# A change to a kernel

A Trainium2 kernel in raw Bass. Each change is traced through the code before it is run; then its result is given, and at the end why.

## The inputs

From the reference program:

~~~python
kernel_name = 'mk_flamingo_gated_d1_seqx_r8_4bc8f0'
~~~

The reference program's inputs, by name, type and shape:

~~~text
x: float32 [32, 64, 512]
ctx_4096: float32 [32, 64, 512]
g_xattn: float32 [1]
g_ffn: float32 [1]
L0_xattn_Wq: float32 [512, 64]
L0_xattn_Wk: float32 [512, 64]
L0_xattn_Wv: float32 [512, 64]
L0_xattn_Wo: float32 [64, 512]
L0_xattn_bo: float32 [64]
L0_xattn_g: float32 [1, 64, 1]
L0_ffn_gate_qweight: int32 [64, 1376]
L0_ffn_gate_scales: float16 [4, 1376]
L0_ffn_gate_zeros: int32 [4, 172]
L0_ffn_up_qweight: int32 [64, 1376]
L0_ffn_up_scales: float16 [4, 1376]
L0_ffn_up_zeros: int32 [4, 172]
L0_ffn_down_qweight: int32 [172, 512]
L0_ffn_down_scales: float16 [11, 512]
L0_ffn_down_zeros: int32 [11, 64]
~~~

## The kernel

This version passes the check below. Parts that the changes do not touch are left out, as marked.

~~~python
from contextlib import ExitStack
import concourse.bass as bass
from concourse import mybir
F32, F32R, BF16, F16, I32 = (mybir.dt.float32, mybir.dt.float32r, mybir.dt.bfloat16, mybir.dt.float16,
                             mybir.dt.int32)
ALU = mybir.AluOpType
ACT = mybir.ActivationFunctionType
AX = mybir.AxisListType
P = 128
BATCH, C, N = 32, 64, 512
HEADS, DH = 8, 64
O = HEADS * DH
OT = O // P
NT = N // P
PAIRS = BATCH // 2
EPS = 1e-5
INTER, GROUP, PACK = 1376, 128, 8
GH = N // GROUP
IT = (INTER + P - 1) // P
ROWS = BATCH * C
CHUNK = 512
CHUNKS = ROWS // CHUNK
TPC = CHUNK // P
XSCALE = 256.0
CONSTS_MADE = 26
WEIGHT_DMAS = 12
def width(it):
    return min(P, INTER - it * P)
# ... lines 29 to 31 left out
        ins = pool.tensor_tensor(out, a, b, op)
# ... lines 33 to 45 left out
def attention(nc, x, ctx, g_xattn, wq, wk, wv, wo, bo, g, xall, stats2):
    with ExitStack() as st:
        def sb(name, shape, dt=F32):
            return st.enter_context(nc.sbuf_tensor(name, shape, dt))
        def sem(name):
            return st.enter_context(nc.semaphore(name))
# ... lines 52 to 68 left out
        bo_col, gate_col, g_col, tanh_col = (sb(n, [P, 1]) for n in ("bo_col", "gate_col", "g_col", "tanh_col"))
# ... lines 70 to 102 left out
        bank = [st.enter_context(nc.psum_tensor(f"bank{i}", [P, 512], F32)) for i in range(8)]
# ... lines 104 to 131 left out
        def masks_made(eng):
            eng.wait_ge(consts_made, CONSTS_MADE)
        @block.sync
        def _(sp):
            def load(p, half, par):
                sp.dma_start(xall[:, p, :], x_rows[p]).then_inc(loaded[par], 16)
                sp.dma_start(ctx_raw[:, par, :], ctx_rows[p]).then_inc(loaded[par], 16)
            def row(ap):
                return ap.rearrange("(c one) -> c one", one=1)
            for w, dst in ((wq, wq_sb), (wk, wk_sb), (wv, wv_sb)):
                for twice in range(2):
                    sp.dma_start(dst[:, :, twice, :], w.rearrange("(t p) c -> p t c", p=P)).then_inc(weights_in, 16)
            sp.dma_start(wo_sb[:, :], wo).then_inc(weights_in, 16)
            load(0, 0, 0)
            load(1, 0, 1)
            for b in range(2):
                half = slice(b * C, (b + 1) * C)
                sp.dma_start(bo_col[half, :], row(bo)).then_inc(weights_in, 16)
                sp.dma_start(g_col[half, :], g.rearrange("one c two -> (one c) two")).then_inc(weights_in, 16)
            sp.dma_start(tanh_col[:, :], row(g_xattn).to_broadcast([P, 1])).then_inc(weights_in, 16)
            def step(p, i, par, project, combine, residual):
                if residual:
                    r2 = p - 2
                    sp.wait_ge(ss_evac, r2 + 1)
                    sp.dma_start(ss_sq[:, :],
                                 ss_rows[0:2, :].rearrange("b (k m) -> b k m", m=8)).then_inc(ss_spread, 16)
                    sp.wait_ge(rn_ready, 2 * r2 + 2)
                    for part in range(2):
                        sp.dma_start(rn_rows[2 * part:2 * part + 2, :].bitcast(F32).rearrange("b (k m) -> b k m", m=8),
                                     rn_parts[:, part, :].bitcast(F32)).then_inc(rn_gathered, 16)
                if combine:
                    r = p - 1
                    sp.wait_ge(d_evac, r + 1)
                    for grp in range(4):
                        sp.dma_start(den_sq[32 * grp:32 * grp + 32, :],
                                     den[32 * grp:32 * grp + 4, :].rearrange("h (k m) -> h k m", m=C)
                                     ).then_inc(den_spread, 16)
                if combine:
                    sp.wait_ge(rden_ready, r + 1)
                    for part in range(2):
                        sp.dma_start(rden_rows[16 * part:16 * part + 16, :].bitcast(F32).rearrange("r (k m) -> r k m", m=C),
                                     rden_parts[:, part, :].bitcast(F32)).then_inc(rden_gathered, 16)
            def step_and_load(p, i, par, project, combine, residual):
                step(p, i, par, project, combine, residual)
                sp.wait_ge(ct_mm, p + 1)
                load(p + 2, i + 1, par)
            step_and_load(0, 0, 0, True, False, False)
            step_and_load(1, 0, 1, True, True, False)
            with sp.Fori(1, PAIRS // 2 - 1) as i:
                step_and_load(2 * i, i, 0, True, True, True)
                step_and_load(2 * i + 1, i, 1, True, True, True)
            step(PAIRS - 2, 0, 0, True, True, True)
            step(PAIRS - 1, 0, 1, True, True, True)
            step(PAIRS, 0, 0, False, True, True)
            step(PAIRS + 1, 0, 1, False, False, True)
        @block.gpsimd
        def _(pool):
            made = [0]
            def then(ins):
                made[0] += 1
                ins.then_inc(consts_made, 1)
                pool.wait_ge(consts_made, made[0])
            then(pool.memset(ident[:, :], 0.0))
            then(pool.memset(head_of_row[:, :, :], 0.0))
            then(pool.memset(head_sum[:, :, :], 0.0))
            then(pool.memset(foldT[:, :, :, :], 0.0))
            then(pool.memset(batch_sum[:, :], 0.0))
            then(pool.memset(minus_half[:, :], -0.5))
            then(pool.memset(ones[:, :], 1.0))
            then(pool.memset(inv_counts[:, 0:1], 0.5))
            then(pool.memset(inv_counts[:, 1:2], 1.0 / N))
            then(pool.memset(half_eps[:, 0:1], 0.5))
            then(pool.memset(half_eps[:, 1:2], EPS))
            then(pool.memset(qmax_rows[:, :].bitcast(F32), 0.0))
            then(pool.memset(rden_rows[:, :].bitcast(F32), 0.0))
            then(pool.memset(rn_rows[:, :].bitcast(F32), 0.0))
            then(pool.memset(batch_of_row[:, :], 0.0))
            then(pool.affine_select(out=ident[:, :], in_=ident[:, :], compare_op=ALU.not_equal, fill=1.0, base=0,
                                    pattern=[[-1, P]], channel_multiplier=1))
            rows = head_of_row[:, :, :].rearrange("r bt (e d) -> r bt e d", e=2)
            for part in range(2):
                then(pool.affine_select(out=rows, in_=rows, compare_op=ALU.not_equal, fill=1.0, base=-16 * part,
                                        pattern=[[-2, 2 * OT], [-1, 2], [0, DH]], channel_multiplier=1))
            rows = batch_of_row[:, :].rearrange("r (b c) -> r b c", b=2)
            for part in range(2):
                then(pool.affine_select(out=rows, in_=rows, compare_op=ALU.not_equal, fill=1.0, base=-2 * part,
                                        pattern=[[-1, 2], [0, C]], channel_multiplier=1))
            for e in range(2):
                half = slice(e * DH, (e + 1) * DH)
                for tt in range(2):
                    then(pool.memset(head_sum[half, tt, :].rearrange("o (m f) -> o m f", f=4)[:, :, 2 * tt + e],
                                     float(DH) ** 0.5))
                then(pool.memset(batch_sum[half, :].rearrange("o (m f) -> o m f", f=2)[:, :, e], 1.0))
            assert made[0] == CONSTS_MADE
            def layernorm(p):
                pool.wait_ge(ln_stats, p + 1)
                moments(pool, stats[:, :], ln_work[:, :], inv_counts[:, :], half_eps[:, :], minus_half[:, 0:1], pool_step, 7 * p).then_inc(rstd_ready, 1)
            def inverse_norm(r):
                pool.wait_ge(ss_bounded, r + 1)
                pool.tensor_tensor(rn_sq[:, :], ss_max[:, :], minus_half[:, :], ALU.pow).then_inc(norm_step, 1)
                pool.wait_ge(norm_step, r + 1)
                pool.tensor_tensor(rn_parts[:, 0, :], rn_sq[:, :], ones[:, :], ALU.mult).then_inc(rn_ready, 1)
                pool.wait_ge(rn_ready, 2 * r + 1)
                pool.tensor_tensor(rn_parts[:, 1, :], rn_sq[:, :], rn_parts[:, 0, :].bitcast(F32),
                                   ALU.subtract).then_inc(rn_ready, 1)
            pool.wait_ge(consts_made, made[0])
            layernorm(0)
            layernorm(1)
            layernorm(2)
            with pool.Fori(2, PAIRS - 1) as p:
                inverse_norm(p - 2)
                layernorm(p + 1)
            inverse_norm(PAIRS - 3)
            inverse_norm(PAIRS - 2)
            inverse_norm(PAIRS - 1)
        def k_slot(b, t):
            return b * OT + t
        @block.scalar
        def _(act):
            act.wait_ge(weights_T, 1)
            act.activation(wqT_hi[:, :], bank[0][:, :], ACT.Copy).then_inc(wT_hi_ready, 1)
            act.wait_ge(weights_T, 2)
            act.activation(wkT_hi[:, :], bank[1][:, :], ACT.Copy, scale=-1.0).then_inc(wT_hi_ready, 1)
            act.wait_ge(weights_T, 3)
            act.activation(woT[:, :, :].rearrange("p t c -> p (t c)"), bank[2][:, 0:OT * C], ACT.Copy).then_inc(wT_ready, 1)
            act.wait_ge(consts_made, CONSTS_MADE)
            act.activation(spread[:, :, :], head_of_row[:, :, :], ACT.Copy).then_inc(wT_ready, 1)
            act.activation(spread_batch[:, :], batch_of_row[:, :], ACT.Copy).then_inc(wT_ready, 1)
            act.activation(minus_spread[:, :, :], head_of_row[:, :, :], ACT.Copy, scale=-1.0).then_inc(wT_ready, 1)
            act.wait_ge(fold_mm, 1)
            for b in range(2):
                rows = slice(b * C, (b + 1) * C)
                for e in range(2):
                    act.activation(foldT[rows, b, e::2, :], bank[3 + e][rows, :].rearrange("c (h d) -> c h d", d=C)[:, e::2, :],
                                   ACT.Copy).then_inc(fold_ready, 1)
            act.wait_ge(weights_in, 16 * WEIGHT_DMAS)
            act.activation(tanh_col[:, :], tanh_col[:, :], ACT.Tanh).then_inc(gate_parts, 1)
            def ctx_high(p, half, par):
                act.wait_ge(loaded[par], 32 * (half + 1))
                for b in range(2):
                    rows = slice(b * C, (b + 1) * C)
                    act.activation(cs[rows, b, :], ctx_raw[rows, par, :], ACT.Copy).then_inc(c_hi, 1)
            def x_high(p, par):
                act.wait_ge(xn_ready, p + 1)
                for b in range(2):
                    rows = slice(b * C, (b + 1) * C)
                    act.activation(xs[rows, par, b, :], xn[rows, :], ACT.Copy).then_inc(x_hi, 1)
            ctx_high(0, 0, 0)
            x_high(0, 0)
            def step(p, i, par, project, combine, residual, last=False):
                r = p - 1
                def k_exps(b):
                    for t in range(OT):
# ... lines 285 to 290 left out
                        act.activation(ek[:, b, t, :], k_ring[t % 2][:, :], ACT.Exp, bias=kneg[:, k_slot(b, t):k_slot(b, t) + 1],
                                       scale=-1.0, accum_out=ksum[:, k_slot(b, t):k_slot(b, t) + 1]).then_inc(k_exp, 1)
                first = isinstance(p, int) and p == 0
                if project:
                    k_exps(0)
                if combine:
                    act.wait_ge(d_mm, r + 1)
                    act.activation(den[:, :], small[0][:, :], ACT.Copy).then_inc(d_evac, 1)
                if project:
                    k_exps(1)
                if combine:
                    act.wait_ge(a_mm, r + 1)
                    act.activation(kctxT[:, :], small[1][:, :], ACT.Copy).then_inc(a_evac, 1)
                if project:
                    act.wait_ge(qmaxT_mm, p + 1)
                    act.activation(qmax_rows[0:16, :], small[0][0:16, :], ACT.Copy).then_inc(qmaxT_evac, 1)
                    if not last:
                        act.wait_ge(k_mm, 8 * p + 8)
                        ctx_high(p + 1, i + par, 1 - par)
                    for b in range(2):
                        for t in range(NT):
                            act.wait_ge(kt_mm, 8 * p + 4 * b + t + 1)
                            act.activation(ekT[:, b, t, :], act_ring[t % 2][:, :], ACT.Copy).then_inc(kt_evac, 1)
                        if b == 1 and not last:
                            x_high(p + 1, 1 - par)
# ... lines 316 to 318 left out
                    act.wait_ge(ct_mm, p + 1)
                    act.activation(ctxT[:, :, :].rearrange("n t c -> n (t c)"), small[0][:, :], ACT.Copy).then_inc(ct_evac, 1)
                if combine:
                    act.wait_ge(f_mm, r + 1)
# ... lines 323 to 326 left out
                    act.wait_ge(ss_mm, r + 1)
                    act.activation(ss_rows[:, :], small[0][0:32, :], ACT.Copy).then_inc(ss_evac, 1)
            step(0, 0, 0, True, False, False)
            step(1, 0, 1, True, True, False)
# ... lines 331 to 337 left out
        def _(pe):
# ... lines 339 to 355 left out
            pe.wait_ge(fold_ready, 4)
            def step(p, i, par, project, combine, residual):
                r = p - 1
                first = isinstance(p, int) and p == 0
                qpar = 1 - par
                def t_and_k(b):
                    for t in range(4):
# ... lines 363 to 378 left out
                        pe.matmul(k_ring[t % 2][:, :], wkT_lo[:, t * P:(t + 1) * P], cs[:, b, :],
                                  start=False, stop=True).then_inc(k_mm, 1)
                def denominators():
                    pe.wait_ge(q_exp, 8 * r + 8)
# ... lines 383 to 402 left out
                def q_max_rows():
# ... lines 404 to 409 left out
                    last.then_inc(qmaxT_mm, 1)
                def act_ring_free(kind, b, t):
                    if t >= 2:
                        pe.wait_ge(kt_evac if kind == "kt" else q_exp, 8 * p + 4 * b + t - 1)
                    elif kind == "q":
                        pe.wait_ge(kt_evac, 8 * p + 4 * b + t + 3)
# ... lines 416 to 457 left out
                def ctx_transposed():
                    pe.wait_ge(loaded[par], 32 * (i + 1))
                    pe.wait_ge(qmaxT_evac, p + 1)
                    for t in range(NT):
                        last = pe.transpose(small[0][:, t * P:(t + 1) * P], ctx_raw[:, par, t * P:(t + 1) * P], ident[:, :])
                    last.then_inc(ct_mm, 1)
# ... lines 464 to 528 left out
        def _(dve):
            for n, (ps, hi, lo, sign) in enumerate(((bank[0], wqT_hi, wqT_lo, 1.0), (bank[1], wkT_hi, wkT_lo, -1.0))):
                dve.wait_ge(wT_hi_ready, n + 1)
                dve.scalar_tensor_tensor(out=lo[:, :], in0=ps[:, :], scalar=sign, in1=hi[:, :].bitcast(F32), op0=ALU.mult,
                                         op1=ALU.subtract).then_inc(wT_lo_ready, 1)
            dve.wait_ge(gate_parts, 1)
            dve.tensor_scalar(gate_col[:, :], g_col[:, :], tanh_col[:, 0:1], float(C) ** 0.5, ALU.mult,
                              ALU.mult).then_inc(gate_parts, 1)
            dve.wait_ge(gate_parts, 2)
            def layernorm_stats(p, half, par):
                masks_made(dve)
                dve.wait_ge(loaded[par], 32 * (half + 1))
                if not (isinstance(p, int) and p == 0):
                    dve.wait_ge(rstd_ready, p)
                dve.bn_stats(stats[:, :], xall[:, p, :]).then_inc(ln_stats, 1)
            def layernorm_apply(p):
                dve.wait_ge(rstd_ready, p + 1)
                dve.tensor_scalar(xn[:, :], xall[:, p, :], ln_work[:, 0:1], ln_work[:, 7:8], ALU.subtract,
                                  ALU.mult).then_inc(xn_ready, 1)
            def low_part(b, hi_ready, count, raw, split, lo_ready):
                rows, other = slice(b * C, (b + 1) * C), slice((1 - b) * C, (2 - b) * C)
                dve.wait_ge(hi_ready, count)
                dve.tensor_tensor(split[other], raw[rows], split[rows].bitcast(F32), ALU.subtract).then_inc(lo_ready, 1)
            def x_low(p, par):
                dve.wait_ge(xn_ready, p + 1)
                for b in range(2):
                    low_part(b, x_hi, 2 * p + b + 1, xn[:, :], xs[:, par, b, :], x_lo)
            def ctx_low(p, par):
                for b in range(2):
                    low_part(b, c_hi, 2 * p + b + 1, ctx_raw[:, par, :], cs[:, b, :], c_lo)
# ... lines 559 to 561 left out
            x_low(0, 0)
            def step(p, i, par, project, combine, residual, last=False):
                r, r2 = p - 1, p - 2
                def maxima(b):
# ... lines 566 to 573 left out
                def normalise(b):
                    for t in range(OT):
                        n = 8 * r + 4 * b + t
                        dve.wait_ge(b_mm, n + 1)
                        e = eq[:, 1 - par, b, t, :]
                        dve.tensor_tensor(e, e, dve_ring[t % 2][:, :], ALU.mult).then_inc(q_norm, 1)
                if project:
                    maxima(0)
                if residual:
                    dve.wait_ge(ss_spread, 16 * (r2 + 1))
                    dve.tensor_scalar(ss_max[:, :], ss_sq[:, :], 1e-24, None, ALU.max).then_inc(ss_bounded, 1)
                if project:
                    if not last:
                        layernorm_stats(p + 1, i + par, 1 - par)
                    maxima(1)
                if combine:
# ... lines 590 to 596 left out
                    dve.tensor_tensor(rden_parts[:, 1, :], rden[:, :], rden_parts[:, 0, :].bitcast(F32),
                                      ALU.subtract).then_inc(rden_ready, 1)
                if project and not last:
                    layernorm_apply(p + 1)
                    ctx_low(p + 1, 1 - par)
                if combine:
                    dve.wait_ge(m_mm, r + 1)
                    dve.wait_ge(kinv_ready, r + 1)
                    dve.tensor_tensor(fold[:, :, :], small[1][:, :].rearrange("o (s c) -> o s c", c=C),
                                      kinv[:, 1 - par, :].unsqueeze(2).to_broadcast([P, 2 * OT, C]),
                                      ALU.mult).then_inc(m_evac, 1)
                if combine:
                    normalise(0)
                if residual:
                    dve.wait_ge(rn_mm, r2 + 1)
                    dve.wait_ge(y_evac, 2 * (r2 + 1))
                    dve.tensor_tensor(yn[:, :], y0[:, :], small[1][:, :], ALU.mult).then_inc(yn_ready, 1)
                    dve.wait_ge(yn_ready, r2 + 1)
                    dve.scalar_tensor_tensor(out=xall[:, r2, :], in0=yn[:, :], scalar=gate_col[:, 0:1],
                                             in1=xall[:, r2, :], op0=ALU.mult, op1=ALU.add).then_inc(x1_done, 1)
                if residual:
                    masks_made(dve)
                    dve.wait_ge(x1_done, r2 + 1)
                    dve.bn_stats(stats2[:, r2, :], xall[:, r2, :]).then_inc(bn2_done, 1)
                if project and not last:
                    x_low(p + 1, 1 - par)
# ... lines 623 to 637 left out
def feed_forward(nc, xall, stats2, g_ffn, gate, up, down, out):
    with ExitStack() as st:
        def sb(name, shape, dt=F32):
            return st.enter_context(nc.sbuf_tensor(name, shape, dt))
        def sem(name):
            return st.enter_context(nc.semaphore(name))
# ... lines 644 to 650 left out
        ZW = 2 * INTER
# ... lines 652 to 657 left out
        scale_T = sb("scale_T", [P, IT, 2 * GH])
        ln_work = sb("ln_work2", [P, PAIRS, 8])
        rstd = sb("rstd2", [P, PAIRS])
        inv_counts, half_eps = sb("inv_counts2", [P, PAIRS, 2]), sb("half_eps2", [P, PAIRS, 2])
        xn = sb("xn2", [P, 2, N])
        xT_hi, xT_lo = sb("xT_hi", [P, GH, ROWS], F16), sb("xT_lo", [P, GH, ROWS], F16)
        tanh_col = sb("tanh_col2", [P, 1])
        acc = sb("acc", [P, 3, 2, CHUNK])
        s_rows = acc[0:2 * GH, :, :, :].rearrange("p a b c -> p (a b c)")[:, 0:INTER]
        sig = sb("sig", [P, CHUNK])
        act_gate = sb("act_gate", [P, CHUNK])
        inter = sb("inter", [P, 2, CHUNK])
        in_hi, in_lo = sb("in_hi", [P, 3, CHUNK], F32R), sb("in_lo", [P, 3, CHUNK], F32R)
        y16 = sb("y16", [P, TPC, N], F16)
        bank = [st.enter_context(nc.psum_tensor(f"ffn_bank{i}", [P, 512], F32)) for i in range(8)]
        y_bank = bank[0:4]
        gu_bank = bank[4:8]
        small_in, made, zero_in = sem("small_in"), sem("made"), [sem("zero_in0"), sem("zero_in1")]
        packed_in, d_scale_in = [sem("packed_in0"), sem("packed_in1")], [sem("d_scale_in0"), sem("d_scale_in1")]
        s_cast, sT_mm, sT_ready, tanh_ready = sem("s_cast"), sem("sT_mm"), sem("sT_ready"), sem("tanh_ready")
        zero_ready, nib, w_int, d_scaled, d_hi, d_lo = (
            sem(n) for n in ("zero_ready", "nib", "w_int", "d_scaled", "d_hi", "d_lo"))
        rstd_step, xn_ready, xT_mm, xT_hi_ready, xT_lo_ready = (
            sem(n) for n in ("rstd_step", "xn2_ready", "xT_mm", "xT_hi_ready", "xT_lo_ready"))
        gu_mm, s0_done, acc_done, sig_ready, gs_ready, inter_ready, in_hi_ready, in_lo_ready, down_mm = (
            sem(n) for n in ("gu_mm", "s0_done", "acc_done", "sig_ready", "gs_ready", "inter_ready", "in_hi_ready",
                             "in_lo_ready", "down_mm"))
        y16_ready, out_ready, stored = sem("y16_ready"), sem("out_ready"), sem("stored")
        zero_parts = [(0, 0, 2), (0, 2, 2), (1, 0, 2), (1, 2, 2), (2, 0, 4), (2, 4, 4), (2, 8, 3)]
        columns = (INTER, INTER, N)
        groups = [(m, k, n) for n, (m, first, count) in enumerate(zero_parts) for k in range(first, first + count)]
        matrices = (gate, up, down)
        block = st.enter_context(nc.Block())
        def rows_of(m, k):
            return width(k) if m == 2 else P
        @block.sync
        def _(sp):
            sp.dma_start(s_rows16[0:GH, :], gate[1]).then_inc(small_in, 16)
            sp.dma_start(s_rows16[GH:2 * GH, :], up[1]).then_inc(small_in, 16)
            sp.dma_start(tanh_col[:, :], g_ffn.rearrange("(c one) -> c one", one=1).to_broadcast([P, 1])).then_inc(small_in, 16)
            done = 0
            downs = 0
            for n, (m, first, count) in enumerate(zero_parts):
                words = columns[m] // PACK
                if n >= 2:
                    sp.wait_ge(zero_ready, n - 1)
                sp.dma_start(zero_packed[:, n % 2, 0:count * words],
                             matrices[m][2][first:first + count, :].rearrange("g w -> (g w)").partition_broadcast(P)
                             ).then_inc(zero_in[n % 2], 16)
                for k in range(first, first + count):
                    if done >= 2:
                        sp.wait_ge(w_int, done - 1)
                    rows = rows_of(m, k)
                    words_k = matrices[m][0][k * GROUP // PACK:(k * GROUP + rows) // PACK, :]
                    sp.dma_start(packed[0:rows, done % 2, 0:columns[m]],
                                 words_k.unsqueeze(1).to_broadcast([rows // PACK, PACK, columns[m]])
                                 ).then_inc(packed_in[done % 2], 16)
                    if m == 2:
                        if downs >= 2:
                            sp.wait_ge(d_scaled, downs - 1)
                        sp.dma_start(d_scale[:, downs % 2, :],
                                     down[1][k:k + 1, :].rearrange("g w -> (g w)").partition_broadcast(P)
                                     ).then_inc(d_scale_in[downs % 2], 16)
                        downs += 1
                    done += 1
            out_rows = out.rearrange("(p two) c n -> p (two c) n", two=2)
            with sp.Fori(0, PAIRS) as tile:
                sp.wait_ge(out_ready, tile + 1)
                sp.dma_start(out_rows[tile], xall[:, tile, :]).then_inc(stored, 16)
            sp.wait_ge(stored, 16 * PAIRS)
        @block.gpsimd
        def _(pool):
            pool.memset(ident[:, :], 0.0).then_inc(made, 1)
            pool.memset(minus_half[:, :], -0.5).then_inc(made, 1)
            pool.iota(lane[:, :], [[0, 1]], base=0, channel_multiplier=4).then_inc(made, 1)
            pool.wait_ge(made, 3)
            pool.affine_select(out=ident[:, :], in_=ident[:, :], compare_op=ALU.not_equal, fill=1.0, base=0,
                               pattern=[[-1, P]], channel_multiplier=1).then_inc(made, 1)
            for col, (t, value) in enumerate(((inv_counts, 0.5), (inv_counts, 1.0 / N), (half_eps, 0.5), (half_eps, EPS))):
                pool.memset(t[:, :, col % 2], value).then_inc(made, 1)
            pool.wait_ge(made, 8)
            moments(pool, stats2[:, :, :], ln_work[:, :, :], inv_counts[:, :, :], half_eps[:, :, :], minus_half[:, :].unsqueeze(2), rstd_step,
                    0).then_inc(rstd_step, 1)
            pool.wait_ge(rstd_step, 8)
            pool.tensor_scalar(rstd[:, :], ln_work[:, :, 7], XSCALE, None, ALU.mult).then_inc(rstd_step, 1)
        @block.scalar
        def _(act):
            act.wait_ge(small_in, 48)
            act.activation(tanh_col[:, :], tanh_col[:, :], ACT.Tanh).then_inc(tanh_ready, 1)
            act.activation(s_rows, s_rows16[:, :], ACT.Copy, scale=1.0 / XSCALE).then_inc(s_cast, 1)
            act.wait_ge(sT_mm, 1)
            act.activation(scale_T[:, 0:IT - 1, :].rearrange("p i s -> p (i s)"), bank[4][:, 0:(IT - 1) * 8], ACT.Copy).then_inc(sT_ready, 1)
            act.activation(scale_T[0:width(IT - 1), IT - 1, :], bank[4][0:width(IT - 1), (IT - 1) * 8:IT * 8], ACT.Copy).then_inc(sT_ready, 1)
            for tile in range(PAIRS):
                act.wait_ge(xT_mm, tile + 1)
                act.activation(xT_hi[:, :, tile * P:(tile + 1) * P], bank[tile % 2][:, :].rearrange("k (g r) -> k g r", g=GH),
                               ACT.Copy).then_inc(xT_hi_ready, 1)
            for k in range(IT):
                act.wait_ge(d_scaled, k + 1)
                act.activation(wd_hi[0:width(k), k, :], d_w[0:width(k), k % 2, :], ACT.Copy).then_inc(d_hi, 1)
            def unit(j, it, first):
                n, w, buf = IT * j + it, width(it), it % 3
                for m in range(2):
                    act.wait_ge(gu_mm, 8 * n + 4 * m + 1)
                    if not (first and it < 2):
                        act.wait_ge(inter_ready, n - 1)
                    act.activation(acc[0:w, buf, m, :], gu_bank[0][0:w, :], ACT.Copy,
                                   scale=scale_T[0:w, it, 4 * m:4 * m + 1]).then_inc(s0_done, 1)
                act.wait_ge(acc_done, 6 * n + 3)
                if not (first and it == 0):
                    act.wait_ge(gs_ready, n)
                act.activation(sig[0:w, :], acc[0:w, buf, 0, :], ACT.Sigmoid).then_inc(sig_ready, 1)
                act.wait_ge(inter_ready, n + 1)
                if not (first and it < 2):
                    act.wait_ge(down_mm, n - 1)
                act.activation(in_hi[0:w, buf, :], inter[0:w, it % 2, :], ACT.Copy).then_inc(in_hi_ready, 1)
            def half_precision(j):
                act.wait_ge(down_mm, IT * j + IT)
                for t in range(TPC):
                    act.activation(y16[:, t, :], y_bank[t][:, :], ACT.Copy).then_inc(y16_ready, 1)
            def chunk(j, first):
                for it in range(IT):
                    unit(j, it, first)
                    if it == 0 and not first:
                        half_precision(j - 1)
                    if it == 2 and not first:
                        act.wait_ge(out_ready, TPC * j)
            chunk(0, True)
            with act.Fori(1, CHUNKS) as j:
                chunk(j, False)
            half_precision(CHUNKS - 1)
        @block.tensor
        def _(pe):
            pe.wait_ge(made, 4)
            pe.wait_ge(s_cast, 1)
            for it in range(IT):
                w = width(it)
                last = pe.transpose(bank[4][0:w, it * 8:(it + 1) * 8], s_rows[:, it * P:it * P + w], ident[0:8, 0:8])
            last.then_inc(sT_mm, 1)
            for tile in range(PAIRS):
                pe.wait_ge(xn_ready, tile + 1)
                if tile >= 2:
                    pe.wait_ge(xT_lo_ready, tile - 1)
                for g in range(GH):
                    last = pe.transpose(bank[tile % 2][:, g * P:(g + 1) * P], xn[:, tile % 2, g * P:(g + 1) * P], ident[:, :])
                last.then_inc(xT_mm, 1)
            pe.wait_ge(sT_ready, 2)
            pe.wait_ge(xT_lo_ready, PAIRS)
            pe.wait_ge(w_int, 2 * GH)
            def gate_up(j, it, job, first):
                n, w, (m, g) = IT * j + it, width(it), divmod(job, GH)
                if not (first and it == 0 and m == 0):
                    if g == 0:
                        pe.wait_ge(s0_done, 2 * n + m)
                    else:
                        pe.wait_ge(acc_done, 3 * (2 * n + m - 1) + g)
                lhsT = w_gu[:, m, g, it * P:it * P + w]
                rows = bass.ds(j * CHUNK, CHUNK)
                pe.matmul(gu_bank[g][0:w, :], lhsT, xT_hi[:, g, rows], start=True, stop=False)
                pe.matmul(gu_bank[g][0:w, :], lhsT, xT_lo[:, g, rows], start=False, stop=True).then_inc(gu_mm, 1)
            def down_product(j, it, k, first):
                n, w, buf = IT * j + it, width(it), it % 3
                kind, t = divmod(k, TPC)
                if k == 0:
                    pe.wait_ge(in_hi_ready, n + 1)
                    if first:
                        pe.wait_ge(d_lo, it + 1)
                    if it == 0 and not first:
                        pe.wait_ge(y16_ready, TPC * j)
                if kind == 2 and t == 0:
                    pe.wait_ge(in_lo_ready, n + 1)
                left = (in_hi, in_hi, in_lo)[kind][0:w, buf, t * P:(t + 1) * P]
                right = (wd_hi, wd_lo, wd_hi)[kind][0:w, it, :]
                ins = pe.matmul(y_bank[t][:, :], left, right, start=(it == 0 and kind == 0), stop=(it == IT - 1 and kind == 2))
                if k == 11:
                    ins.then_inc(down_mm, 1)
            def chunk(j, first):
                for it in range(IT):
                    before = None if first and it == 0 else (j, it - 1, first) if it else (j - 1, IT - 1, first)
                    k = 0
                    for job in range(8):
                        gate_up(j, it, job, first)
                        while before and k < 12 * (job + 1) // 8:
                            down_product(before[0], before[1], k, before[2])
                            k += 1
            chunk(0, True)
            with pe.Fori(1, CHUNKS) as j:
                chunk(j, False)
            for k in range(12):
                down_product(CHUNKS - 1, IT - 1, k, False)
        @block.vector
        def _(dve):
            dve.wait_ge(made, 4)
            dve.tensor_scalar(nibble[:, :], lane[:, :], 31, None, ALU.bitwise_and).then_inc(nib, 1)
            dve.wait_ge(rstd_step, 9)
            for tile in range(PAIRS):
                if tile >= 2:
                    dve.wait_ge(xT_mm, tile - 1)
                dve.tensor_scalar(xn[:, tile % 2, :], xall[:, tile, :], ln_work[:, tile, 0:1], rstd[:, tile:tile + 1],
                                  ALU.subtract, ALU.mult).then_inc(xn_ready, 1)
                dve.wait_ge(xT_hi_ready, tile + 1)
                cols = slice(tile * P, (tile + 1) * P)
                dve.tensor_tensor(xT_lo[:, :, cols], bank[tile % 2][:, :].rearrange("k (g r) -> k g r", g=GH),
                                  xT_hi[:, :, cols], ALU.subtract).then_inc(xT_lo_ready, 1)
            dve.wait_ge(nib, 1)
            done = 0
            for n, (m, first_group, count) in enumerate(zero_parts):
# ... lines 865 to 873 left out
                for k in range(first_group, first_group + count):
# ... lines 875 to 882 left out
                    if m == 2:
                        dve.scalar_tensor_tensor(out=d_int[0:rows, :], in0=word, scalar=1.0, in1=z, op0=ALU.subtract,
                                                 op1=ALU.subtract).then_inc(w_int, 1)
                        dve.wait_ge(w_int, done + 1)
                        dve.wait_ge(d_scale_in[k % 2], 16 * (k // 2 + 1))
                        if k >= 2:
                            dve.wait_ge(d_hi, k - 1)
                        dve.tensor_tensor(d_w[0:rows, k % 2, :], d_int[0:rows, :], d_scale[0:rows, k % 2, :],
                                          ALU.mult).then_inc(d_scaled, 1)
                        dve.wait_ge(d_hi, k + 1)
                        dve.tensor_tensor(wd_lo[0:rows, k, :], d_w[0:rows, k % 2, :], wd_hi[0:rows, k, :].bitcast(F32),
                                          ALU.subtract).then_inc(d_lo, 1)
                    else:
                        dve.scalar_tensor_tensor(out=w_gu[:, m, k, :], in0=word, scalar=1.0, in1=z, op0=ALU.subtract,
                                                 op1=ALU.subtract).then_inc(w_int, 1)
                    done += 1
            dve.wait_ge(tanh_ready, 1)
            dve.wait_ge(sT_ready, 2)
            def sum_groups(j, it, m, first):
                n, w, buf = IT * j + it, width(it), it % 3
                for g in range(1, GH):
                    dve.wait_ge(gu_mm, 8 * n + 4 * m + g + 1)
                    if g == 1:
                        dve.wait_ge(s0_done, 2 * n + m + 1)
                    else:
                        dve.wait_ge(acc_done, 3 * (2 * n + m) + g - 1)
                    dve.scalar_tensor_tensor(out=acc[0:w, buf, m, :], in0=gu_bank[g][0:w, :],
                                             scalar=scale_T[0:w, it, 4 * m + g:4 * m + g + 1], in1=acc[0:w, buf, m, :],
                                             op0=ALU.mult, op1=ALU.add).then_inc(acc_done, 1)
            def low_part(j, it):
                n, w = IT * j + it, width(it)
                dve.wait_ge(in_hi_ready, n + 1)
                dve.tensor_tensor(in_lo[0:w, it % 3, :], inter[0:w, it % 2, :], in_hi[0:w, it % 3, :].bitcast(F32),
                                  ALU.subtract).then_inc(in_lo_ready, 1)
            def residual(j):
                for t in range(TPC):
                    tile = TPC * j + t
                    dve.wait_ge(y16_ready, tile + 1)
                    dve.scalar_tensor_tensor(out=xall[:, tile, :], in0=y16[:, t, :], scalar=tanh_col[:, 0:1],
                                             in1=xall[:, tile, :], op0=ALU.mult, op1=ALU.add).then_inc(out_ready, 1)
            def chunk(j, first):
                for it in range(IT):
                    n, w, buf = IT * j + it, width(it), it % 3
                    sum_groups(j, it, 0, first)
                    if it > 0:
                        low_part(j, it - 1)
                    elif not first:
                        low_part(j - 1, IT - 1)
                    sum_groups(j, it, 1, first)
                    dve.wait_ge(sig_ready, n + 1)
                    dve.tensor_tensor(act_gate[0:w, :], acc[0:w, buf, 0, :], sig[0:w, :], ALU.mult).then_inc(gs_ready, 1)
                    dve.wait_ge(gs_ready, n + 1)
                    dve.wait_ge(acc_done, 6 * n + 6)
                    dve.tensor_tensor(inter[0:w, it % 2, :], act_gate[0:w, :], acc[0:w, buf, 1, :],
                                      ALU.mult).then_inc(inter_ready, 1)
                    if it == 1 and not first:
                        residual(j - 1)
            chunk(0, True)
            with dve.Fori(1, CHUNKS) as j:
                chunk(j, False)
            low_part(CHUNKS - 1, IT - 1)
            residual(CHUNKS - 1)
_INS = ["x", "ctx_4096", "g_xattn", "g_ffn", "L0_xattn_Wq", "L0_xattn_Wk", "L0_xattn_Wv", "L0_xattn_Wo", "L0_xattn_bo",
        "L0_xattn_g", "L0_ffn_gate_qweight", "L0_ffn_gate_scales", "L0_ffn_gate_zeros", "L0_ffn_up_qweight",
        "L0_ffn_up_scales", "L0_ffn_up_zeros", "L0_ffn_down_qweight", "L0_ffn_down_scales", "L0_ffn_down_zeros"]
def build(nc, x, ctx, g_xattn, g_ffn, wq, wk, wv, wo, bo, g, gate_q, gate_s, gate_z, up_q, up_s, up_z, down_q, down_s,
          down_z, out):
    with ExitStack() as st:
        xall = st.enter_context(nc.sbuf_tensor("xall", [P, PAIRS, N], F32))
        stats2 = st.enter_context(nc.sbuf_tensor("stats2", [P, PAIRS, 6], F32))
        attention(nc, x, ctx, g_xattn, wq, wk, wv, wo, bo, g, xall, stats2)
        feed_forward(nc, xall, stats2, g_ffn, (gate_q, gate_s, gate_z), (up_q, up_s, up_z), (down_q, down_s, down_z), out)
def kernel(**inputs):
# ... lines 956 to 960 left out
    for name in _INS:
        a = np.ascontiguousarray(inputs[name])
        arrays[f"in_{name}"] = a
        args.append(nc.dram_tensor(f"in_{name}", a.shape, mybir.dt.from_np(a.dtype), kind="ExternalInput").ap())
    out = nc.dram_tensor("out_x", (BATCH, C, N), F32, kind="ExternalOutput").ap()
# ... lines 966 to 968 left out
~~~

## The check

Each version is built for the chip and then run in the instruction-level simulator with its race detector on. The run must end, and the outputs must be finite and agree with the reference within bounds. A version can fail by a data race, a semaphore race, a deadlock, NaN or inf, wrong values, a read of memory that it has not written, or a refusal by the build. The simulator fills memory that was never written with NaN and refuses most reads of bytes that still belong to an earlier tile.

## Change 1, to the kernel above

~~~diff
--- before.py
+++ after.py
@@ -666,7 +666,7 @@
         s_rows = acc[0:2 * GH, :, :, :].rearrange("p a b c -> p (a b c)")[:, 0:INTER]
         sig = sb("sig", [P, CHUNK])
         act_gate = sb("act_gate", [P, CHUNK])
-        inter = sb("inter", [P, 2, CHUNK])
+        inter = sb("inter", [P, CHUNK])
         in_hi, in_lo = sb("in_hi", [P, 3, CHUNK], F32R), sb("in_lo", [P, 3, CHUNK], F32R)
         y16 = sb("y16", [P, TPC, N], F16)
         bank = [st.enter_context(nc.psum_tensor(f"ffn_bank{i}", [P, 512], F32)) for i in range(8)]
@@ -679,15 +679,19 @@
             sem(n) for n in ("zero_ready", "nib", "w_int", "d_scaled", "d_hi", "d_lo"))
         rstd_step, xn_ready, xT_mm, xT_hi_ready, xT_lo_ready = (
             sem(n) for n in ("rstd_step", "xn2_ready", "xT_mm", "xT_hi_ready", "xT_lo_ready"))
-        gu_mm, s0_done, acc_done, sig_ready, gs_ready, inter_ready, in_hi_ready, in_lo_ready, down_mm = (
+        gu_mm, s0_done, acc_done, sig_ready, gs_ready, inter_ready, in_hi_ready, in_lo_ready, down_mm, y_mm = (
             sem(n) for n in ("gu_mm", "s0_done", "acc_done", "sig_ready", "gs_ready", "inter_ready", "in_hi_ready",
-                             "in_lo_ready", "down_mm"))
+                             "in_lo_ready", "down_mm", "y_mm"))
         y16_ready, out_ready, stored = sem("y16_ready"), sem("out_ready"), sem("stored")
         zero_parts = [(0, 0, 2), (0, 2, 2), (1, 0, 2), (1, 2, 2), (2, 0, 4), (2, 4, 4), (2, 8, 3)]
         columns = (INTER, INTER, N)
         groups = [(m, k, n) for n, (m, first, count) in enumerate(zero_parts) for k in range(first, first + count)]
         matrices = (gate, up, down)
         block = st.enter_context(nc.Block())
+        def last_unit(j, it, first):
+            if it:
+                return j, it - 1, first
+            return None if first else (j - 1, IT - 1, isinstance(j, int) and j == 1)
         def rows_of(m, k):
             return width(k) if m == 2 else P
         @block.sync
@@ -740,6 +744,18 @@
                     0).then_inc(rstd_step, 1)
             pool.wait_ge(rstd_step, 8)
             pool.tensor_scalar(rstd[:, :], ln_work[:, :, 7], XSCALE, None, ALU.mult).then_inc(rstd_step, 1)
+            def low_part(j, it, first):
+                n, w = IT * j + it, width(it)
+                pool.wait_ge(in_hi_ready, n + 1)
+                if not (first and it < 2):
+                    pool.wait_ge(down_mm, n - 1)
+                pool.tensor_tensor(in_lo[0:w, it % 3, :], inter[0:w, :], in_hi[0:w, it % 3, :].bitcast(F32),
+                                   ALU.subtract).then_inc(in_lo_ready, 1)
+            for it in range(IT):
+                low_part(0, it, True)
+            with pool.Fori(1, CHUNKS) as j:
+                for it in range(IT):
+                    low_part(j, it, False)
         @block.scalar
         def _(act):
             act.wait_ge(small_in, 48)
@@ -755,37 +771,55 @@
             for k in range(IT):
                 act.wait_ge(d_scaled, k + 1)
                 act.activation(wd_hi[0:width(k), k, :], d_w[0:width(k), k % 2, :], ACT.Copy).then_inc(d_hi, 1)
-            def unit(j, it, first):
-                n, w, buf = IT * j + it, width(it), it % 3
-                for m in range(2):
-                    act.wait_ge(gu_mm, 8 * n + 4 * m + 1)
-                    if not (first and it < 2):
-                        act.wait_ge(inter_ready, n - 1)
-                    act.activation(acc[0:w, buf, m, :], gu_bank[0][0:w, :], ACT.Copy,
-                                   scale=scale_T[0:w, it, 4 * m:4 * m + 1]).then_inc(s0_done, 1)
-                act.wait_ge(acc_done, 6 * n + 3)
+            def open_sum(j, it, m, first):
+                n, w = IT * j + it, width(it)
+                act.wait_ge(gu_mm, 8 * n + m + 1)
+                if not (first and it < 2):
+                    act.wait_ge(inter_ready, n - 1)
+                act.activation(acc[0:w, it % 3, m, :], gu_bank[m][0:w, :], ACT.Copy,
+                               scale=scale_T[0:w, it, 4 * m:4 * m + 1]).then_inc(s0_done, 1)
+            def sigmoid(j, it, first):
+                n, w = IT * j + it, width(it)
+                act.wait_ge(acc_done, 6 * n + 5)
                 if not (first and it == 0):
                     act.wait_ge(gs_ready, n)
-                act.activation(sig[0:w, :], acc[0:w, buf, 0, :], ACT.Sigmoid).then_inc(sig_ready, 1)
+                act.activation(sig[0:w, :], acc[0:w, it % 3, 0, :], ACT.Sigmoid).then_inc(sig_ready, 1)
+            def high_part(j, it, first):
+                n, w = IT * j + it, width(it)
                 act.wait_ge(inter_ready, n + 1)
                 if not (first and it < 2):
                     act.wait_ge(down_mm, n - 1)
-                act.activation(in_hi[0:w, buf, :], inter[0:w, it % 2, :], ACT.Copy).then_inc(in_hi_ready, 1)
-            def half_precision(j):
-                act.wait_ge(down_mm, IT * j + IT)
-                for t in range(TPC):
-                    act.activation(y16[:, t, :], y_bank[t][:, :], ACT.Copy).then_inc(y16_ready, 1)
+                act.activation(in_hi[0:w, it % 3, :], inter[0:w, :], ACT.Copy).then_inc(in_hi_ready, 1)
+            def half_precision(j, t):
+                act.wait_ge(y_mm, TPC * j + t + 1)
+                act.activation(y16[:, t, :], y_bank[t][:, :], ACT.Copy).then_inc(y16_ready, 1)
             def chunk(j, first):
                 for it in range(IT):
-                    unit(j, it, first)
-                    if it == 0 and not first:
-                        half_precision(j - 1)
+                    before = last_unit(j, it, first)
+                    evacuate = not first and it == 1
+                    if before:
+                        sigmoid(*before)
                     if it == 2 and not first:
+                        half_precision(j - 1, 3)
+                    open_sum(j, it, 0, first)
+                    if evacuate:
+                        half_precision(j - 1, 0)
+                    open_sum(j, it, 1, first)
+                    if evacuate:
+                        half_precision(j - 1, 1)
+                    if before:
+                        high_part(*before)
+                    if evacuate:
+                        half_precision(j - 1, 2)
+                    if it == IT - 1 and not first:
                         act.wait_ge(out_ready, TPC * j)
             chunk(0, True)
             with act.Fori(1, CHUNKS) as j:
                 chunk(j, False)
-            half_precision(CHUNKS - 1)
+            sigmoid(CHUNKS - 1, IT - 1, False)
+            high_part(CHUNKS - 1, IT - 1, False)
+            for t in range(TPC):
+                half_precision(CHUNKS - 1, t)
         @block.tensor
         def _(pe):
             pe.wait_ge(made, 4)
@@ -805,46 +839,52 @@
             pe.wait_ge(xT_lo_ready, PAIRS)
             pe.wait_ge(w_int, 2 * GH)
             def gate_up(j, it, job, first):
-                n, w, (m, g) = IT * j + it, width(it), divmod(job, GH)
-                if not (first and it == 0 and m == 0):
-                    if g == 0:
-                        pe.wait_ge(s0_done, 2 * n + m)
-                    else:
-                        pe.wait_ge(acc_done, 3 * (2 * n + m - 1) + g)
+                n, w, (g, m) = IT * j + it, width(it), divmod(job, 2)
+                if job < 4:
+                    if not (first and it == 0):
+                        pe.wait_ge(acc_done, 6 * n - 3 + job)
+                elif job < 6:
+                    pe.wait_ge(s0_done, 2 * n + job - 3)
+                else:
+                    pe.wait_ge(acc_done, 6 * n + job - 5)
                 lhsT = w_gu[:, m, g, it * P:it * P + w]
                 rows = bass.ds(j * CHUNK, CHUNK)
-                pe.matmul(gu_bank[g][0:w, :], lhsT, xT_hi[:, g, rows], start=True, stop=False)
-                pe.matmul(gu_bank[g][0:w, :], lhsT, xT_lo[:, g, rows], start=False, stop=True).then_inc(gu_mm, 1)
-            def down_product(j, it, k, first):
+                pe.matmul(gu_bank[job % 4][0:w, :], lhsT, xT_hi[:, g, rows], start=True, stop=False)
+                pe.matmul(gu_bank[job % 4][0:w, :], lhsT, xT_lo[:, g, rows], start=False, stop=True).then_inc(gu_mm, 1)
+            def down_product(j, it, first, k):
                 n, w, buf = IT * j + it, width(it), it % 3
-                kind, t = divmod(k, TPC)
+                kind, t = divmod(k, TPC) if it < IT - 1 else (k % 3, k // 3)
                 if k == 0:
                     pe.wait_ge(in_hi_ready, n + 1)
                     if first:
                         pe.wait_ge(d_lo, it + 1)
-                    if it == 0 and not first:
-                        pe.wait_ge(y16_ready, TPC * j)
+                if it == 0 and not first and kind == 0:
+                    pe.wait_ge(y16_ready, TPC * (j - 1) + t + 1)
                 if kind == 2 and t == 0:
                     pe.wait_ge(in_lo_ready, n + 1)
                 left = (in_hi, in_hi, in_lo)[kind][0:w, buf, t * P:(t + 1) * P]
                 right = (wd_hi, wd_lo, wd_hi)[kind][0:w, it, :]
                 ins = pe.matmul(y_bank[t][:, :], left, right, start=(it == 0 and kind == 0), stop=(it == IT - 1 and kind == 2))
-                if k == 11:
+                if it == IT - 1 and kind == 2:
+                    ins.then_inc(y_mm, 1)
+                elif k == 11:
                     ins.then_inc(down_mm, 1)
             def chunk(j, first):
                 for it in range(IT):
-                    before = None if first and it == 0 else (j, it - 1, first) if it else (j - 1, IT - 1, first)
+                    before = last_unit(j, it, first)
+                    before = before and last_unit(*before)
                     k = 0
                     for job in range(8):
                         gate_up(j, it, job, first)
                         while before and k < 12 * (job + 1) // 8:
-                            down_product(before[0], before[1], k, before[2])
+                            down_product(*before, k)
                             k += 1
             chunk(0, True)
             with pe.Fori(1, CHUNKS) as j:
                 chunk(j, False)
-            for k in range(12):
-                down_product(CHUNKS - 1, IT - 1, k, False)
+            for it in (IT - 2, IT - 1):
+                for k in range(12):
+                    down_product(CHUNKS - 1, it, False, k)
         @block.vector
         def _(dve):
             dve.wait_ge(made, 4)
@@ -898,50 +938,48 @@
                     done += 1
             dve.wait_ge(tanh_ready, 1)
             dve.wait_ge(sT_ready, 2)
-            def sum_groups(j, it, m, first):
+            def add_group(j, it, job):
+                n, w, (g, m) = IT * j + it, width(it), divmod(job, 2)
+                dve.wait_ge(gu_mm, 8 * n + job + 1)
+                if g == 1:
+                    dve.wait_ge(s0_done, 2 * n + m + 1)
+                else:
+                    dve.wait_ge(acc_done, 6 * n + job - 3)
+                dve.scalar_tensor_tensor(out=acc[0:w, it % 3, m, :], in0=gu_bank[job % 4][0:w, :],
+                                         scalar=scale_T[0:w, it, 4 * m + g:4 * m + g + 1], in1=acc[0:w, it % 3, m, :],
+                                         op0=ALU.mult, op1=ALU.add).then_inc(acc_done, 1)
+            def activated(j, it, first):
                 n, w, buf = IT * j + it, width(it), it % 3
-                for g in range(1, GH):
-                    dve.wait_ge(gu_mm, 8 * n + 4 * m + g + 1)
-                    if g == 1:
-                        dve.wait_ge(s0_done, 2 * n + m + 1)
-                    else:
-                        dve.wait_ge(acc_done, 3 * (2 * n + m) + g - 1)
-                    dve.scalar_tensor_tensor(out=acc[0:w, buf, m, :], in0=gu_bank[g][0:w, :],
-                                             scalar=scale_T[0:w, it, 4 * m + g:4 * m + g + 1], in1=acc[0:w, buf, m, :],
-                                             op0=ALU.mult, op1=ALU.add).then_inc(acc_done, 1)
-            def low_part(j, it):
-                n, w = IT * j + it, width(it)
-                dve.wait_ge(in_hi_ready, n + 1)
-                dve.tensor_tensor(in_lo[0:w, it % 3, :], inter[0:w, it % 2, :], in_hi[0:w, it % 3, :].bitcast(F32),
-                                  ALU.subtract).then_inc(in_lo_ready, 1)
-            def residual(j):
-                for t in range(TPC):
-                    tile = TPC * j + t
-                    dve.wait_ge(y16_ready, tile + 1)
-                    dve.scalar_tensor_tensor(out=xall[:, tile, :], in0=y16[:, t, :], scalar=tanh_col[:, 0:1],
-                                             in1=xall[:, tile, :], op0=ALU.mult, op1=ALU.add).then_inc(out_ready, 1)
+                dve.wait_ge(sig_ready, n + 1)
+                if not (first and it == 0):
+                    dve.wait_ge(inter_ready, n)
+                dve.tensor_tensor(act_gate[0:w, :], acc[0:w, buf, 0, :], sig[0:w, :], ALU.mult).then_inc(gs_ready, 1)
+                dve.wait_ge(gs_ready, n + 1)
+                dve.wait_ge(acc_done, 6 * n + 6)
+                if not (first and it == 0):
+                    dve.wait_ge(in_lo_ready, n)
+                dve.tensor_tensor(inter[0:w, :], act_gate[0:w, :], acc[0:w, buf, 1, :],
+                                  ALU.mult).then_inc(inter_ready, 1)
+            def residual(j, t):
+                tile = TPC * j + t
+                dve.wait_ge(y16_ready, tile + 1)
+                dve.scalar_tensor_tensor(out=xall[:, tile, :], in0=y16[:, t, :], scalar=tanh_col[:, 0:1],
+                                         in1=xall[:, tile, :], op0=ALU.mult, op1=ALU.add).then_inc(out_ready, 1)
             def chunk(j, first):
                 for it in range(IT):
-                    n, w, buf = IT * j + it, width(it), it % 3
-                    sum_groups(j, it, 0, first)
-                    if it > 0:
-                        low_part(j, it - 1)
-                    elif not first:
-                        low_part(j - 1, IT - 1)
-                    sum_groups(j, it, 1, first)
-                    dve.wait_ge(sig_ready, n + 1)
-                    dve.tensor_tensor(act_gate[0:w, :], acc[0:w, buf, 0, :], sig[0:w, :], ALU.mult).then_inc(gs_ready, 1)
-                    dve.wait_ge(gs_ready, n + 1)
-                    dve.wait_ge(acc_done, 6 * n + 6)
-                    dve.tensor_tensor(inter[0:w, it % 2, :], act_gate[0:w, :], acc[0:w, buf, 1, :],
-                                      ALU.mult).then_inc(inter_ready, 1)
-                    if it == 1 and not first:
-                        residual(j - 1)
+                    before = last_unit(j, it, first)
+                    if before:
+                        activated(*before)
+                    for job in range(2, 8):
+                        add_group(j, it, job)
+                    if 3 <= it < 3 + TPC and not first:
+                        residual(j - 1, it - 3)
             chunk(0, True)
             with dve.Fori(1, CHUNKS) as j:
                 chunk(j, False)
-            low_part(CHUNKS - 1, IT - 1)
-            residual(CHUNKS - 1)
+            activated(CHUNKS - 1, IT - 1, False)
+            for t in range(TPC):
+                residual(CHUNKS - 1, t)
 _INS = ["x", "ctx_4096", "g_xattn", "g_ffn", "L0_xattn_Wq", "L0_xattn_Wk", "L0_xattn_Wv", "L0_xattn_Wo", "L0_xattn_bo",
         "L0_xattn_g", "L0_ffn_gate_qweight", "L0_ffn_gate_scales", "L0_ffn_gate_zeros", "L0_ffn_up_qweight",
         "L0_ffn_up_scales", "L0_ffn_up_zeros", "L0_ffn_down_qweight", "L0_ffn_down_scales", "L0_ffn_down_zeros"]
~~~

### Trace

**Step 1. The hunks in order.**
- `inter` loses its two-buffer axis and becomes `[P, CHUNK]`.
- Semaphore `y_mm` is new, and helper `last_unit` returns the preceding unit.
- `low_part` moves from Vector to the gpsimd queue. It writes `in_lo` and increments `in_lo_ready`.
- Scalar: `unit` splits into `open_sum`, `sigmoid` and `high_part`. `half_precision` goes tile by tile on `y_mm`.
- Tensor: job order becomes (g, m), with banks `gu_bank[job % 4]`. Down products lag two units, and the last unit of a chunk increments `y_mm`.
- Vector: `add_group`, `activated` one unit behind, and a per-tile `residual`.

**Step 2. Sizes.** IT = (1376 + 127) // 128 = 11, with units it = 0..10 and width(10) = 96. ROWS = 2048, so CHUNKS = 4, and the loops run chunk 0 outside and j = 1, 2, 3 inside `Fori`. n = 11j + it runs 0..43. SBUF shrinks by 2 KiB per partition.

**Step 3. Are the four gate/up banks protected?** Jobs 0,1 use gu_bank 0,1; jobs 2,3 use 2,3; jobs 4,5 use 0,1; jobs 6,7 use 2,3. `add_group` for jobs 2..7 gives acc_done 6n+1..6n+6.
- Job 0 of unit n overwrites the bank read by job 4 of unit n-1, which is increment 6(n-1)+3 = 6n-3. The line `acc_done, 6 * n - 3 + job` asks just that. Jobs 1, 2, 3 ask 6n-2, 6n-1, 6n, matching jobs 5, 6, 7.
- Job 4 asks s0_done 2n+1 and job 5 asks 2n+2, the two `open_sum` reads.
- Jobs 6 and 7 ask 6n+1 and 6n+2, the reads by jobs 2 and 3.

All eight reuse distances are covered.

**Step 4. Is the accumulator chain ordered?** `add_group` at g = 1 waits s0_done 2n+m+1. For job 4 the wait is acc_done 6n+1, its predecessor job 2; for job 7 it is 6n+4, which is job 5. `sigmoid` waits 6n+5, which is job 6, the last m = 0 sum. For acc reuse, `open_sum` waits inter_ready n-1, so unit n-2 is consumed. At the chunk seam, n = 11 has buffer 0, last used by it = 9 (n = 9 = n-2), and the wait of 10 covers it.

**Step 5. Can the single `inter` be overwritten early?** `activated` for unit n waits `in_lo_ready, n`, so the gpsimd read of unit n-1 has ended. That read itself followed `in_hi_ready` n, after the Scalar read. `act_gate` is guarded by `inter_ready, n`. `sig` is guarded by `gs_ready, n` on Scalar. The gpsimd operands `inter`, `in_hi` and `in_lo` are all SBUF, so the engine's lack of PSUM access does not matter here.

**Step 6. `y_bank` and `y16`.** For it = 10, `(k % 3, k // 3)` ends tile t at k = 3t+2, and kind 2 increments `y_mm` four times per chunk. Scalar reads tile t after y_mm 4(j-1)+t+1. The next chunk's it = 0 matmul waits y16_ready 4(j-1)+t+1 at kind 0. `y16` reuse is held by `out_ready, TPC * j` at it = 10. Vector issues those residuals at it = 3..6, so that wait can be met.

**Step 7. Are the `d_lo` waits lost?** In the first trip of the loop, units 9 and 10 of chunk 0 arrive with `first` False, so `d_lo` is not waited for them. The Vector engine wrote `wd_lo` for all k before its first `add_group`, and the Trainium skill states that its queue is strict FIFO. Tensor has waited many later acc_done increments by then. Those increments come from instructions well after the `d_lo` writes, so the bytes are in place.

**Step 8. How many times does `down_mm` rise?** The lines are
`if it == IT - 1 and kind == 2: ins.then_inc(y_mm, 1)` and `elif k == 11: ins.then_inc(down_mm, 1)`.
For it = 0..9, k = 11 increments `down_mm`. For it = 10, k = 11 gives kind 2 and t = 3, so the first branch is taken and `down_mm` does not rise. That is 10 increments per chunk, where there were 11. The waits still read `down_mm, n - 1` with n = 11j + it, in both `high_part` and `low_part`. Does the shortfall matter?

**Step 9. Chunk 0 and the seam.** For n = 2 the wait is 1, met by unit 0. For n = 10 it is 9, met by unit 8. For n = 11 it is 10, met by unit 9, the former owner of buffer 0. For these the count still equals what is needed.

**Step 10. Chunk 1, with one increment missing.** For n = 12 the wait is 11. Increments so far are 10 (units 0..9), unit 10 gives none, and unit 11 gives the 11th. `high_part(12)` is issued on Scalar in iteration n = 13, after both `open_sum` calls. `down_product` of unit 11 runs on Tensor in iteration 13 and needs in_hi_ready 12 and in_lo_ready 12, both from unit 11. Tensor's jobs 4..7 need s0_done and acc_done of unit 13. Scalar issues the former before blocking; Vector's `activated(12)` needs sig_ready 13 and in_lo_ready 12, which are available. So this is met, only later. The same holds through n = 21: its wait of 20 is met by unit 20, run in iteration 22. No buffer is released too soon, as the wait is now stronger.

**Step 11. Chunk 2.** n = 22 (j = 2, it = 0): `high_part` waits `down_mm` >= 21. Units 0..9 and 11..20 give 20 increments; units 10 and 21 give none. The 21st increment can come only from k = 11 of unit 22. That unit's `down_product` at k = 0 waits `in_hi_ready, n + 1` = 23, and the 23rd `in_hi_ready` is the activation standing behind this very wait on Scalar. Tensor cannot skip to a later unit, since its instructions are issued in program order. `low_part` of unit 22 on gpsimd also waits in_hi_ready 23 and stops. Neither side can move. No other line in the printed feed-forward code increments `down_mm`.

**Step 12. Does anything else fail earlier?** Steps 3 to 7 show the new reuses ordered up to that point, and `y_mm` and `down_mm` each rise from Tensor alone. The left-out attention parts are unchanged by the diff. The lines left out of the Vector section (865 to 873, 875 to 882) lie in the dequantisation, and their text cannot supply a Tensor increment that the printed `down_product` omits.

**Step 13. Weighing.** The certain fault on every schedule is the `down_mm` shortfall: 10 per chunk against waits counting 11. It is absorbed by the two-unit slack in chunk 1 and closes a circle at n = 22 between Scalar's `high_part` and Tensor's `down_product`. The forecast is a deadlock in the third chunk.

Verdict before the run: it deadlocks (chance of passing: 3 in 100).

### Result

The version deadlocked.

~~~text
DeadlockException: Deadlock detected!
simulate(): machine quiescent with 6 timeline(s) still parked — deadlock:
  Core 0: ACT waits for PE, PE waits for ACT.
  The program has branches, so an instruction said to be still to come may never run.
  Core 0: ACT is stuck at I-3006 (Activation, kernel.py:792): down_mm (Sem189) is 20 and must be >= 21. PE I-3857 (Matmult, kernel.py:867) adds 1 on each pass of its loop, and PE is stuck in that loop at I-5859; 10 more instructions would add to it.
  Core 0: PE is stuck at I-5859 (FusedRegOps, just before kernel.py:867): in_hi_ready (Sem187) is 22 and must be >= 23. ACT I-2972 (Activation, kernel.py:792) adds 1 on each pass of its loop, and ACT is stuck in that loop at I-3006; 11 more instructions would add to it.
  Core 0: SP is stuck at I-5824 (FusedRegOps, just before kernel.py:730): out_ready (Sem192) is 4 and must be >= 5. DVE I-5310 (TensorScalarPtr, kernel.py:966) adds 1 on each pass of its loop, and DVE is stuck in that loop at I-5184; 7 more instructions would add to it.
  Core 0: DVE is stuck at I-5184 (EventSemaphore, just before kernel.py:956): sig_ready (Sem184) is 23 and must be >= 24. ACT I-2949 (Activation, kernel.py:786) adds 1 on each pass of its loop, and ACT is stuck in that loop at I-3006; 11 more instructions would add to it.
  Core 0: PL is stuck at I-2696 (RegisterAlu, just before kernel.py:752): in_hi_ready (Sem187) is 22 and must be >= 23. ACT I-2972 (Activation, kernel.py:792) adds 1 on each pass of its loop, and ACT is stuck in that loop at I-3006; 11 more instructions would add to it.
~~~

## Trying a fix

Steps 8 and 11 found this fault. ACT's line, `down_mm` 20 against 21, is `high_part` at n = 22; PE's, `in_hi_ready` 22 against 23, is that unit's `down_product`. Unit 10 must raise `down_mm`, so tile 3 can use it instead of `y_mm`.

~~~diff
--- before.py
+++ after.py
@@ -792,5 +792,8 @@
                 act.activation(in_hi[0:w, it % 3, :], inter[0:w, :], ACT.Copy).then_inc(in_hi_ready, 1)
             def half_precision(j, t):
-                act.wait_ge(y_mm, TPC * j + t + 1)
+                if t == TPC - 1:
+                    act.wait_ge(down_mm, IT * j + IT)
+                else:
+                    act.wait_ge(y_mm, (TPC - 1) * j + t + 1)
                 act.activation(y16[:, t, :], y_bank[t][:, :], ACT.Copy).then_inc(y16_ready, 1)
             def chunk(j, first):
@@ -866,8 +869,8 @@
                 right = (wd_hi, wd_lo, wd_hi)[kind][0:w, it, :]
                 ins = pe.matmul(y_bank[t][:, :], left, right, start=(it == 0 and kind == 0), stop=(it == IT - 1 and kind == 2))
-                if it == IT - 1 and kind == 2:
+                if k == 11:
+                    ins.then_inc(down_mm, 1)
+                elif it == IT - 1 and kind == 2:
                     ins.then_inc(y_mm, 1)
-                elif k == 11:
-                    ins.then_inc(down_mm, 1)
             def chunk(j, first):
                 for it in range(IT):
~~~

Every unit now raises `down_mm` once, 44 in all, so each `n - 1` wait names unit n-2. `y_mm` rises three times a chunk, for k = 2, 5, 8, as its new wait counts. Tile 3 waits 11j + 11, raised by its own last product, issued before Tensor needs that `y16`. No memory is added. The risk left is a race in the last two chunks, which never finished before. Chance of passing: 92 in 100.

The patched version passed the check.

The run confirms that the patched version ends with matching values and no race found, the last two chunks included; it was not run on a chip. The patch cures the fault: `down_mm` again counts each of the 44 units. Tile 3 waits for the same product as before, now under `down_mm`, so no order is added. What it gives up is a single semaphore for all four tiles; `y_mm` counts three per chunk.

## Why change 1 failed

The rule is code arithmetic: a wait must not ask for an increment that depends on that wait. Before the change `if k == 11` counted every unit, so the wait `act.wait_ge(down_mm, n - 1)`, then in `unit` and now in `high_part`, named unit n-2. A chip would hang too (not run); the Trainium skill page on debugging hangs lists unsatisfiable semaphore waits as a cause.

The trace in hindsight. Steps 8 to 11 decided it, and they hold: 10 increments per chunk, the slack absorbed through unit 21, then a wait at unit 22 that only unit 22 could meet. Vector's `sig_ready` 23 of 24 and the sync queue's `out_ready` 4 of 5 also fit, since chunk 1's residuals come from it = 3 of chunk 2. The gate/up bank, `acc`, `inter` and `d_lo` orders of steps 3, 4, 5 and 7 stand in lines that the patched version does not touch, so its pass settles them for the simulator. Of step 6 it changes the count that `half_precision` waits for: `y_mm` rises three times per chunk, and tile 3 goes by `down_mm`. Step 12 set left-out lines aside without resting on them.

To carry over. When a change moves some increments of a semaphore to a new one, recount what the old semaphore reaches per loop trip against every remaining wait formula. Carry the count past the first trips, since buffering slack can hide a shortfall of one per chunk until a later chunk.
